# A change to a kernel

A Trainium2 kernel in raw Bass. Each change is traced through the code before it is run; then its result is given, and at the end why.

## The inputs

From the reference program:

~~~python
kernel_name = 'mk_macaron_d1_jaxref_r8_4bf8b1'
~~~

The reference program's inputs, by name, type and shape:

~~~text
L0_attn_x: float32 [4, 512, 256]
L0_attn_Wq: float32 [256, 256]
L0_attn_bq: float32 [256]
L0_attn_Wk: float32 [256, 256]
L0_attn_bk: float32 [256]
L0_attn_Wv: float32 [256, 256]
L0_attn_bv: float32 [256]
L0_attn_Wo: float32 [256, 256]
L0_attn_bo: float32 [256]
L0_ffn_Wg: float32 [8, 256, 256]
L0_ffn_Wu: float32 [8, 256, 256]
L0_ffn_Wd: float32 [8, 256, 256]
L0_ffn_Wr: float32 [256, 8]
L0_ffn_temperature: float32 [1]
~~~

## The kernel

This version passes the check below. Parts that the changes do not touch are left out, as marked.

~~~python
import concourse.bass as bass
from concourse import mybir
from contextlib import ExitStack
F32 = mybir.dt.float32
F32R = mybir.dt.float32r
BF16 = mybir.dt.bfloat16
I32 = mybir.dt.int32
ALU = mybir.AluOpType
ACT = mybir.ActivationFunctionType
AX = mybir.AxisListType
P = 128
BATCH, T, D = 4, 512, 256
E, F = 8, 256
H = 16
HD = D // H
KT = D // P
FT = F // P
NT = BATCH * T // P
QT = T // P
EPS = 1e-5
GOLD = 0.36787944117144233
LOWER = 0.21231792754821915
UPPER = 0.5
MASKED = -1.0e30
RSQRT_SEED = float(0x5F3759DF)
CB = E * FT
NBLOCK = 2 * BATCH
NCH = NBLOCK * CB
# ... lines 29 to 35 stand in the diff
HM = P // HD
Q_PARTS = (0, 0, 0, 1, 1, 2)
K_PARTS = (0, 1, 2, 0, 1, 0)
KROWS = len(Q_PARTS) * HD
SROWS = KROWS + 2
LAYOUT = [[(0, 0, 0)], [(1, 0, 0)], [(0, 1, 0), (0, 3, 384)], [(1, 1, 0), (1, 3, 384)],
          [(0, 2, 0), (1, 2, 256)]]
WHERE = {(h, j): (k, c) for k, row in enumerate(LAYOUT) for h, j, c in row}
PB = len(LAYOUT)
# ... lines 45 to 51 stand in the diff
    return ap.bitcast(F32)
class Chain:
    def __init__(self, eng, sem):
        self.eng, self.sem, self.count = eng, sem, 0
    def __call__(self, ins):
# ... lines 57 to 150 stand in the diff
        def sb(name, shape, dt=F32):
            return ctx.enter_context(nc.sbuf_tensor(name, shape, dt))
        def sem(name):
            return ctx.enter_context(nc.semaphore(name))
        def bank(name):
# ... lines 156 to 169 stand in the diff
        wd = [sb(f"wd{i}", [P, FT, 2 * D], F32R) for i in range(NWD)]
        wa = sb("wa", [P, 4, KT, 2 * D], F32R)
        wr = sb("wr", [P, KT, 2 * E], F32R)
        temp = sb("temp", [P, 1])
# ... lines 174 to 183 stand in the diff
        rev = sb("rev", [P, QT, E])
# ... lines 185 to 188 left out
        rstd = sb("rstd", [P, NT])
# ... lines 190 to 197 left out
        wb = [sb(f"wb{i}", [P, T]) for i in range(NWB)]
        wt = sb("wt", [QT * E, P])
        z = sb("z", [P, QT, E])
        th = sb("th", [P, QT, E])
# ... lines 202 to 210 stand in the diff
        top = sb("top", [P, QT])
        sums = sb("sums", [P, 4, QT])
        wts = sb("wts", [P, E, QT])
        q_st = sb("q_st", [P, NST, GH, T], BF16)
        k_st = sb("k_st", [P, NST, GH, T], BF16)
        probs_at = nc.sbuf_base
# ... lines 217 to 219 left out
        mx = [sb(f"mx{i}", [P, GH * QT]) for i in range(2)]
# ... lines 221 to 238 stand in the diff
        wts_dram = dram("wts_rows", (NBLOCK, E, QT, P), F32)
        wd_dram = dram("wd_parts", (E, P, FT * 2 * D), F32)
        qk_dram = dram("qk_parts", (BATCH, 2 * KT, 3, P, T), BF16)
        x_in = [sem(f"x_in{b}") for b in range(BATCH)]
# ... lines 243 to 250 stand in the diff
        wb_ld = [sem(f"wb_ld{i}") for i in range(NWB)]
# ... lines 252 to 259 left out
        ra_full = sem("ra_full")
# ... lines 261 to 265 left out
        nd_done = sem("nd_done")
        te_done = sem("te_done")
# ... lines 268 to 276 left out
        qk_st = [sem(f"qk_st{i}") for i in range(2)]
        st_ld = [sem(f"st_ld{i}") for i in range(NST)]
# ... lines 279 to 284 left out
        def full(it):
            return USE[it] + 1
        def rbank(it):
            return ra[USE[it] % NA]
        def emptied(it):
            return ra_free[USE[it] % NA], USE[it] // NA + 1
        def loads_of(n, ring, first):
            return sum(1 for k in range(first, n + 1) if k % ring == n % ring)
        with nc.Block() as block:
            @block.tensor
            def _(pe):
# ... lines 296 to 303 stand in the diff
                        if USE[it] >= NA:
                            pe.wait_ge(ra_free[USE[it] % NA], USE[it] // NA)
                    if kind in ("g", "u"):
# ... lines 307 to 309 left out
                        if c == 0:
                            if n % CB == 0 and not s:
# ... lines 312 to 318 stand in the diff
                        w_hi, w_lo = wgu_hi[:, e, c, col:col + P], wgu_lo[:, e, c, col:col + P]
# ... lines 320 to 322 left out
                        if c == KT - 1:
                            last.then_inc(gu_full, 1)
                    if kind == "d":
                        n, i = it[1:]
                        q, k, m, f = n // CB, n % CB, n // FT, n % FT
# ... lines 328 to 334 stand in the diff
                                pe.wait_ge(x_done, 2 * q)
                        w_hi, w_lo = wd[m % NWD][:, f, 0:D], wd[m % NWD][:, f, D:2 * D]
# ... lines 337 to 343 left out
                    if kind in ("xt", "x"):
# ... lines 345 to 353 left out
                        last.then_inc(ra_full, 1)
                    if kind == "z":
# ... lines 356 to 362 stand in the diff
                                mm(b_, xt_hi[q % 2][:, c, tok], wr[:, c, :], start=c == 0, stop=False)
                                last = mm(b_, xt_lo[q % 2][:, c, tok], wr[:, c, :], start=False, stop=c == KT - 1)
                        last.then_inc(ra_full, 1)
                    if kind == "wt":
                        pe.wait_ge(wts_done, it[1] + 1)
# ... lines 368 to 382 stand in the diff
                        hi, lo = (x2_hi, x2_lo) if kind == "v" else (ct_hi[it[2]], ct_lo[it[2]])
                        if kind == "wo":
# ... lines 385 to 391 stand in the diff
                                mm(b_, hi[:, c, tok], w_hi, start=False, stop=False)
                                mm(b_, hi[:, c, tok], w_lo, start=False, stop=False)
                                last = mm(b_, lo[:, c, tok], w_hi, start=False, stop=c == KT - 1)
                        last.then_inc(ra_full, 1)
                    if kind == "max":
# ... lines 397 to 403 stand in the diff
                        G = it[1] * GR + it[2]
                        pe.wait_ge(*emptied(("max", it[1], it[2], GH * QT - 1)))
                        transpose(o[0:GH * QT, 0:P], mx[G % 2][:, :]).then_inc(ra_full, 1)
# ... lines 407 to 412 stand in the diff
                            hh = 2 * pr + hp
                            last = mm(o[:, c:c + T - j * P], k_st[0:SROWS, G % NST, hh, j * P:(j + 1) * P],
                                      q_st[0:SROWS, G % NST, hh, j * P:T], start=True, stop=True)
                        last.then_inc(ra_full, 1)
# ... lines 417 to 442 left out
            def _(act):
                act.dma_start(stage_r[:, :, :], A["Wr"].rearrange("(k p) e -> p k e", p=P)).then_inc(small_in, 16)
                act.dma_start(temp[:, :], A["temp"]).then_inc(small_in, 16)
# ... lines 446 to 477 stand in the diff
                        act.wait_ge(stage_in[i], 48 * ((E + k) // NSTAGE) + 32)
# ... lines 479 to 485 stand in the diff
                            act.wait_ge(st_done, it[1] + 1)
# ... lines 487 to 493 left out
                    if kind == "xt":
                        q, m = it[1:]
                        nc.scalar.activation(xt_hi[q % 2][:, :, m * HT:(m + 1) * HT],
                                             o[:, :].rearrange("p (c t) -> p c t", c=KT),
                                             ACT.Copy).then_inc(xhi_done, 1)
                    if kind == "route" and it[2] == 0:
                        act.wait_ge(*emptied(("z", it[1])))
                        act.wait_ge(rows_done, 2)
# ... lines 502 to 510 stand in the diff
                            act.wait_ge(w_st, 16 * q)
                        nc.scalar.activation(wt[:, :], o[0:QT * E, 0:P], ACT.Copy).then_inc(freed, 1)
# ... lines 513 to 519 left out
                    if kind == "hi":
# ... lines 521 to 523 left out
                            act.wait_ge(down_done, n - NHT + 1)
# ... lines 525 to 543 stand in the diff
                        b, f, u = it[1:]
                        k = b * 8 + f * 4 + u
                        act.wait_ge(*emptied(("qk", b, f, u)))
# ... lines 547 to 553 stand in the diff
                                                   o[:, :].rearrange("p (i h c) -> p i h c", i=2, c=HD), ACT.Copy)
                        ins.then_inc(freed, 1)
                    if kind == "mt":
                        G = it[1] * GR + it[2]
# ... lines 558 to 564 stand in the diff
                            act.dma_start(q_st[KROWS + c:KROWS + c + 1, G % NST, :, :].rearrange("a h t -> a (h t)"),
# ... lines 566 to 574 stand in the diff
                        nc.scalar.activation(probs[:, r // PB, r % PB, :], o[:, :], ACT.Exp,
                                             scale=HD ** -0.5).then_inc(freed, 1)
                    if kind == "pv":
                        b, g = it[1:]
                        if b + g > 0:
                            act.wait_ge(ra_full, full(("t1", b, g - 1) if g else ("t1", b - 1, GR - 1)))
# ... lines 581 to 586 stand in the diff
            def _(dve):
                link = Chain(dve, own)
                a3 = (slice(None),) * 3
                def wide(ap):
                    return ap.unsqueeze(2).to_broadcast([P, QT, E])
# ... lines 592 to 614 left out
                def best(vals):
# ... lines 616 to 618 left out
                    link(nc.vector.tensor_reduce(out=top[:, :], in_=eq[a3], axis=AX.X, op=ALU.max))
# ... lines 620 to 633 stand in the diff
                        link(nc.vector.scalar_tensor_tensor(out=second[a3], in0=pick[a3], scalar=MASKED, in1=ndist[a3],
                                                            op0=ALU.mult, op1=ALU.add))
                    if k == 2:
                        best(second[a3])
                        link(nc.vector.tensor_tensor(eq[a3], rev[a3], wide(top[:, :]), ALU.is_equal))
# ... lines 639 to 660 stand in the diff
                            dve.wait_ge(ra_full, full(("wt", q - 1)))
# ... lines 662 to 698 stand in the diff
                        if k == 0 and kind == "rstd" and q < BATCH:
# ... lines 700 to 737 left out
                    if kind == "add":
# ... lines 739 to 741 left out
                        for m in range(2):
                            xt = x_res[:, b * QT + 2 * m:b * QT + 2 * m + 2, :].rearrange("p i d -> p (i d)")
                            nc.vector.tensor_tensor(xt, dn[m][:, :], xt, ALU.add).then_inc(x_done, 1)
# ... lines 745 to 752 stand in the diff
                        dve.wait_ge(qk_h, k + 1)
# ... lines 754 to 758 left out
                    if kind == "ql":
# ... lines 760 to 762 left out
                        nc.vector.tensor_tensor(parts[k % 2][:, 2, :], rest[:, :], parts[k % 2][:, 1, :],
                                                ALU.subtract).then_inc(qk_l, 1)
# ... lines 765 to 770 stand in the diff
                                                       accum_out=mx[(b * GR + g) % 2][:, s:s + 1]).then_inc(freed, 1)
                    if kind == "mt":
                        dve.wait_ge(mh_done, it[1] * GR + it[2] + 1)
# ... lines 774 to 794 left out
            def _(pool):
# ... lines 796 to 809 left out
                assert chain.count == CONSTS
# ... lines 811 to 817 stand in the diff
                        m = n // FT
# ... lines 819 to 822 left out
                    if kind == "exp" and it[3] % PB == PB - 1:
                        pr = it[3] // PB
                        pool.wait_ge(*emptied(it))
                        keep_causal(probs[:, pr, :, 0:P], 5)
                        keep_causal(probs[:, pr, 2:4, 3 * P:4 * P], 2)
# ... lines 828 to 834 stand in the diff
                        sp.dma_start(x_res[:, b * QT:(b + 1) * QT, :],
                                     A["x"][b].rearrange("(i p) d -> p i d", p=P)).then_inc(x_in[b], 16)
                    if kind == "ld":
# ... lines 838 to 858 stand in the diff
                        m = it[1]
                        e = m % E
                        sp.wait_ge(wd_st[e % NWD], 16 * (e // NWD + 1))
# ... lines 862 to 883 left out
                    if kind == "st":
                        b, g = it[1:]
                        G, m = b * GR + g, g // 2
                        for i in range(2):
# ... lines 888 to 899 stand in the diff
                        sp.wait_ge(x_done, 2 * q + 2)
# ... lines 901 to 933 left out
~~~

## The check

Each version is built for the chip and then run in the instruction-level simulator with its race detector on. The run must end, and the outputs must be finite and agree with the reference within bounds. A version can fail by a data race, a semaphore race, a deadlock, NaN or inf, wrong values, a read of memory that it has not written, or a refusal by the build. The simulator fills memory that was never written with NaN and refuses most reads of bytes that still belong to an earlier tile. The race detector takes semaphore waits and drains, with what follows from them, as order. Queue order serves between TensorE's matmuls and transposes, except in the row-tile case below; on another engine it does not order a compute instruction's write after an earlier compute instruction's read, whatever the distance. It also counts as data races, when nothing orders them, two engines on one PSUM bank and 32-partition quadrant, reads included; two matmuls from different row tiles of one tiling mode into one bank and quadrant; and two Pool instructions in which different Q7 cores both read or both write the same 16 partitions, the cores being counted from each operand's start partition. A wait on an engine's compute instruction covers its earlier compute instructions. Most reads of SBUF or PSUM bytes last written under another tensor's name are refused, padding included.

## Change 1, to the kernel above

~~~diff
--- before.py
+++ after.py
@@ -29,7 +29,7 @@
 LAG = 2
 NG, NA = 3, 3
 NHID, NHT = 3, 2
-NWB, NWD, NSTAGE, NST = 3, 3, 3, 3
+NWB, NWD, NSTAGE, NST = 2, 2, 3, 3
 GH = 4
 GR = H // GH
 HT = T // 2
@@ -45,7 +45,6 @@
 GB = 2 * PB
 MASKS = 3
 CONSTS = 9
-AHEAD = 7
 ROUTE_PIECES = 5
 RSTD_PIECES = 4
 def f32(ap):
@@ -57,94 +56,102 @@
         self.count += 1
         ins.then_inc(self.sem, 1)
         self.eng.wait_ge(self.sem, self.count)
-def attention_items(b):
-    s = [(("arstd", b, k), 1.0) for k in range(RSTD_PIECES)] + [(("aln", b, 0), 1.2), (("aln", b, 1), 1.2)]
-    for f in range(2):
-        s += [(("x", b, f), 3.0)]
-        for u in range(4):
-            s += [(("qk", b, f, u), 1.6), (("ql", b, f, u), 0.9)]
-            if f == 1 and u == 1:
-                s += [(("st", b, 0), 0.0), (("st", b, 1), 0.0)]
-            if f == 1 and u == 3:
-                s += [(("st", b, 2), 0.0)]
-        s += [(("v", b, f), 2.0)]
-    s += [(("gap",), 4.0)]
-    s += [(("max", b, 0, k), 1.0) for k in range(GH * QT)]
-    for g in range(GR):
-        nxt = [(("max", b, g + 1, k), 0.8) for k in range(GH * QT)] if g + 1 < GR else []
-        fill = nxt[:AHEAD] if nxt else [(("gap",), 0.8)] * AHEAD
-        nxt = nxt[AHEAD:]
-        s += [(("mt", b, g), 1.0)] + fill[:3]
-        s += [(("pv", b, g - 1), 2.5)] if g else []
-        s += [(("st", b, 3), 0.0)] if g == 1 else []
-        s += fill[3:5] + ([(("t1", b, g - 1), 1.2)] if g else []) + fill[5:]
-        for r in range(GB):
-            s += [(("exp", b, g, r), 1.0)] + nxt[:1]
-            nxt = nxt[1:]
-    s += [(("gap",), 3.0), (("pv", b, GR - 1), 4.0), (("t1", b, GR - 1), 3.0)]
-    s += [(("t2", b, 0), 1.5), (("t2", b, 1), 1.5), (("wo", b, 0), 2.5), (("wo", b, 1), 2.5)]
-    return s
-def prep_items(q):
-    s = [(("rstd", q, k), 0.25 * k) for k in range(RSTD_PIECES)]
-    s += [(("ln", q, 0), 1.1), (("ln", q, 1), 1.3), (("xt", q, 0), 1.7), (("xt", q, 1), 2.1), (("z", q), 2.7)]
-    s += [(("route", q, k), 3.2 + 0.5 * k) for k in range(ROUTE_PIECES)]
-    return s + [(("wt", q), 5.9)]
+M0, PERIOD = 27.1, 4.64
 def schedule():
     at = []
     def put(t, *items):
         at.extend((t, it) for it in items)
     for n in range(NCH):
         put(n, ("g", n, 0))
-        put(n + 0.17, ("g", n, 1), ("t", n))
+        put(n + 0.17, ("g", n, 1))
+        put(n + 0.18, ("t", n))
         put(n + 0.34, ("u", n, 0))
-        put(n + 0.50, ("u", n, 1), ("h", n))
+        put(n + 0.50, ("u", n, 1))
+        put(n + 0.51, ("h", n))
         for i in range(QT):
             put(n + LAG + 0.66 + 0.08 * i, ("d", n, i))
-        put(n + 1.19, ("hi", n))
-        put(n + 1.7, ("lo", n))
+        put(n + 0.85, ("hi", n))
+        put(n + 1.5, ("lo", n))
     for q in range(NBLOCK):
-        put(CB * (q + 1) + LAG - 1 + 0.94, ("add", q))
+        put(CB * (q + 1) + LAG - 1 + 0.95, ("add", q))
     for e in range(E):
         put(2 * e - 7.5 if e else -20, ("ld", e))
         put(2 * e - 3.0 if e else -8.6, ("sg", e))
-        put(2 * e - 2.02 if e else -8.0, ("sd", e))
-        put(2 * e - 1.9, ("wds", e))
+        put(2 * e + 0.05 if e >= NWD else 2 * e - 2.02, ("sd", e))
+        put(2 * e + 0.2, ("wds", e))
     for k in range(2):
-        put(2 * (E + k) - 7.5, ("la", k))
-        put(2 * (E + k) - 3.0, ("sa", k))
-    put(-21, ("ldx", 0))
-    put(-6.0, ("ldx", 1))
-    put(-1.0, ("ldx", 2))
-    put(3.0, ("ldx", 3))
+        put(2 * (E + k) - 5.5, ("la", k))
+        put(2 * (E + k) - 1.0, ("sa", k))
+    for b, t in enumerate((-21, -6.0, -1.0, 3.0)):
+        put(t, ("ldx", b))
+    wt_at = {0: 1.15}
+    put(-9.4, ("small",))
+    put(-9.3, ("ln", 0, 0), ("ln", 0, 1))
+    put(-9.2, ("xt", 0, 0), ("xt", 0, 1))
+    put(-8.3, ("z", 0))
+    put(1.15, ("wt", 0))
     for k in range(RSTD_PIECES):
         put(-9.5, ("rstd", 0, k))
-    put(-9.4, ("ln", 0, 0), ("ln", 0, 1))
-    put(-9.3, ("xt", 0, 0), ("xt", 0, 1))
-    put(-8.3, ("z", 0))
     for k in range(ROUTE_PIECES):
         put(-7.9 + 0.1 * k, ("route", 0, k))
-    put(1.15, ("wt", 0))
-    wt_at = {0: 1.15}
     for q in range(1, NBLOCK):
-        start = CB * (q - 1) + {6: 7.5, 7: 7.8}.get(q, 4.0)
-        for it, dt in prep_items(q):
-            put(start + dt, it)
-        wt_at[q] = start + 5.9
-    for n in range(NBLOCK * E):
-        put(max(2 * n - 4.0, wt_at[n // E] + 0.05), ("wb", n))
-        if n >= E:
-            put(2 * n - 2.04, ("wdl", n))
-    first, span = 17.95, 21.4
+        start = CB * (q - 1) + {7: 7.8}.get(q, 5.0)
+        for k in range(RSTD_PIECES):
+            put(start + 0.25 * k, ("rstd", q, k))
+        put(start + 1.2, ("ln", q, 0))
+        put(start + 1.4, ("ln", q, 1))
+        put(start + 2.0, ("xt", q, 0))
+        put(start + 2.4, ("xt", q, 1))
+        put(start + 3.0, ("z", q))
+        for k in range(ROUTE_PIECES):
+            put(start + 3.75 + 0.35 * k, ("route", q, k))
+        wt_at[q] = start + 5.8
+        put(wt_at[q], ("wt", q))
+    for m in range(NBLOCK * E):
+        put(max(2 * m - 1.7, wt_at[m // E] + 0.35), ("wb", m))
+        if m >= E:
+            put(2 * m + 0.1, ("wdl", m))
     for b in range(BATCH):
-        items = attention_items(b)
-        total = sum(w for _, w in items)
-        done = 0.0
-        for it, w in items:
-            put(first + span * (b + done / total) + 0.005, it)
-            done += w
-    order = [it for _, it in sorted(at, key=lambda x: x[0]) if it[0] != "gap"]
-    assert len(set(order)) == len(order)
-    return order
+        meet = [M0 + PERIOD * (b * GR + g) for g in range(GR + 1)]
+        head = meet[0] - (10.2 if b else 7.65)
+        for k in range(RSTD_PIECES):
+            put(head - 1.5 + 0.25 * k, ("arstd", b, k))
+        put(head - 0.4, ("aln", b, 0))
+        put(head - 0.2, ("aln", b, 1))
+        for f in range(2):
+            put(head + 2.3 * f, ("x", b, f))
+            for u in range(4):
+                put(head + 2.3 * f + 0.5 + 0.4 * u, ("qk", b, f, u))
+                put(head + 2.3 * f + 0.7 + 0.4 * u, ("ql", b, f, u))
+        for f in range(2):
+            put(meet[0] + 1.0 + 0.5 * f if b else head + 4.4 + 0.5 * f, ("v", b, f))
+        for g in range(GR):
+            loads = (head + 3.9, head + 4.0, head + 4.7, meet[2] - 1.5)
+            put(max(loads[g], meet[g - 1] - 1.5 if g else 0), ("st", b, g))
+            for k in range(GH * QT):
+                put(meet[g] - PERIOD + 0.15 + 0.27 * k if b + g else meet[0] - 2.1 + 0.115 * k, ("max", b, g, k))
+            put(meet[g], ("mt", b, g))
+            put(meet[g] + 0.35, ("mx", b, g))
+            for r in range(GB):
+                put(meet[g] + 1.1 + 0.33 * r, ("exp", b, g, r))
+            put(meet[g + 1] + 0.45, ("pv", b, g))
+            put(meet[g + 1] + 1.3, ("t1", b, g))
+        for p in range(2):
+            put(meet[GR] + 2.4 + 0.2 * p, ("t2", b, p))
+            put(meet[GR] + 3.0 + 0.5 * p, ("wo", b, p))
+    assert len({it for _, it in at}) == len(at)
+    return at
+DELAY = {
+    "act": {"t": 0.19, "hi": 0.34, "xt": 0.12, "x": 0.12, "route": -0.25, "wt": 0.08, "qk": 0.14, "ql": 0.16, "v": 0.45,
+            "max": 0.0, "mt": 0.08, "exp": 0.06, "pv": 0.48, "t2": 0.12},
+    "dve": {"t": 0.32, "h": 0.19, "add": 0.07, "xt": 0.25, "x": 0.25, "z": 0.38, "qk": 0.26, "ql": 0.26, "max": 0.05,
+            "mt": 0.2, "t1": 0.12, "t2": 0.24, "wo": 0.4},
+    "pool": {"exp": 0.2},
+    "sp": {"wt": 0.2, "ql": 0.4, "add": 0.3},
+}
+def order_of(at, engine):
+    late = DELAY.get(engine, {})
+    return [it for _, it in sorted(((t + late.get(it[0], 0.0), it) for t, it in at), key=lambda x: x[0])]
 RING = ("xt", "z", "wt", "x", "qk", "v", "max", "mt", "exp", "pv", "t1", "t2", "wo")
 def build(nc, A, out):
     with ExitStack() as ctx:
@@ -156,14 +163,16 @@
             return ctx.enter_context(nc.psum_tensor(name, [P, 512], F32))
         def dram(name, shape, dt):
             return nc.dram_tensor(name, shape, dt, kind="Internal").ap()
-        ORDER = schedule()
-        USE = {it: k for k, it in enumerate(it for it in ORDER if it[0] in RING)}
+        at = schedule()
+        PE_ORDER, ACT_ORDER, DVE_ORDER, POOL_ORDER, SP_ORDER = (
+            order_of(at, e) for e in ("pe", "act", "dve", "pool", "sp"))
+        USE = {it: k for k, it in enumerate(it for it in PE_ORDER if it[0] in RING)}
         XN_BEFORE, latest = {}, {}
-        for it in ORDER:
-            if it[0] in ("ln", "aln") and it[2] in latest:
-                XN_BEFORE[it] = latest[it[2]]
-            if it[0] in ("xt", "x"):
-                latest[it[2]] = it
+        for it in ACT_ORDER:
+            if it[0] in ("ln", "aln"):
+                if it[2] in latest:
+                    XN_BEFORE[it] = latest[it[2]]
+                latest[it[2]] = ("xt" if it[0] == "ln" else "x",) + it[1:]
         x_res = sb("x_res", [P, NT, D])
         wgu_hi = sb("wgu_hi", [P, E, KT, 2 * F], F32R)
         wgu_lo = sb("wgu_lo", [P, E, KT, 2 * F], F32R)
@@ -174,10 +183,7 @@
         half_rt = sb("half_rt", [P, 1])
         bq = sb("bq", [P, KT])
         bk = sb("bk", [P, KT])
-        rows_in = sb("rows_in", [2, 2, D])
-        rows_hi = sb("rows_hi", [2, 2, D], F32R)
         rows = sb("rows", [2, 2, D], F32R)
-        ones_f = sb("ones_f", [2, P])
         ones = sb("ones", [2, P], F32R)
         sel = sb("sel", [2, 1])
         ident = sb("ident", [P, P])
@@ -202,9 +208,7 @@
         inh = sb("inh", [P, QT, E])
         zone = sb("zone", [P, QT, E])
         ndist = sb("ndist", [P, QT, E])
-        texp = sb("texp", [P, 2, QT, E])
-        rnum = sb("rnum", [P, 2, QT, E])
-        rden = sb("rden", [P, 2, QT, E])
+        near = sb("near", [P, 2, QT, E])
         eq = sb("eq", [P, QT, E])
         pick = sb("pick", [P, QT, E])
         second = sb("second", [P, QT, E])
@@ -221,18 +225,21 @@
         mp = sb("mp", [GH * QT, 2, P], BF16)
         cx = sb("cx", [P, T])
         rec = sb("rec", [P, QT * GH])
-        cn_at = nc.sbuf_base
         cn = sb("cn", [P, QT, D])
+        x2_at = nc.sbuf_base
+        x2_hi = sb("x2_hi", [P, KT, T], F32R)
+        x2_lo = sb("x2_lo", [P, KT, T], F32R)
+        parts = [sb(f"parts{i}", [P, 3, HT], BF16) for i in range(2)]
+        rest = sb("rest", [P, HT])
         def over(name, shape, dt, at):
             return nc.alloc_sbuf_tensor_at(name, shape, dt, offset=at)
-        x2_hi = over("x2_hi", [P, KT, HT], F32R, cn_at)
-        x2_lo = over("x2_lo", [P, KT, HT], F32R, cn_at + 2048)
+        ct_hi = [over(f"ct_hi{i}", [P, KT, HT], F32R, x2_at + 2048 * i) for i in range(2)]
+        ct_lo = [over(f"ct_lo{i}", [P, KT, HT], F32R, x2_at + 4096 + 2048 * i) for i in range(2)]
         stage = [over(f"stage{i}", [P, KT, 3 * D], F32, probs_at + 6144 * i) for i in range(NSTAGE)]
-        stage_r = over("stage_r", [P, KT, E], F32, probs_at + 6144 * NSTAGE)
-        parts = [over(f"parts{i}", [P, 3, HT], BF16, probs_at + 1536 * i) for i in range(2)]
-        ct_hi = [over(f"ct_hi{i}", [P, KT, HT], F32R, probs_at + 6144 + 4096 * i) for i in range(2)]
-        ct_lo = [over(f"ct_lo{i}", [P, KT, HT], F32R, probs_at + 8192 + 4096 * i) for i in range(2)]
-        rest = over("rest", [P, HT], F32, probs_at + 3072)
+        stage_r = over("stage_r", [P, KT, E], F32, x2_at + 5120)
+        rows_in = over("rows_in", [2, 2, D], F32, x2_at)
+        rows_hi = over("rows_hi", [2, 2, D], F32R, x2_at + 2048)
+        ones_f = over("ones_f", [2, P], F32, x2_at + 4096)
         gu = [bank(f"gu{i}") for i in range(NG)]
         dn = [bank(f"dn{i}") for i in range(2)]
         ra = [bank(f"ra{i}") for i in range(NA)]
@@ -243,8 +250,14 @@
         small_in = sem("small_in")
         stage_in = [sem(f"stage_in{i}") for i in range(NSTAGE)]
         consts = sem("consts")
-        split_hi = sem("split_hi")
-        split_lo = sem("split_lo")
+        g_hi = sem("g_hi")
+        g_lo = sem("g_lo")
+        d_hi = sem("d_hi")
+        d_lo = sem("d_lo")
+        a_hi = sem("a_hi")
+        a_lo = sem("a_lo")
+        r_hi = sem("r_hi")
+        r_lo = sem("r_lo")
         rows_done = sem("rows_done")
         wd_st = [sem(f"wd_st{i}") for i in range(NWD)]
         wd_ld = [sem(f"wd_ld{i}") for i in range(NWD)]
@@ -296,8 +309,8 @@
                 mm = nc.tensor.matmul
                 def transpose(o, in_):
                     return nc.tensor.transpose(o, in_, ident[:, :])
-                pe.wait_ge(consts, CONSTS)
-                for it in ORDER:
+                pe.wait_ge(consts, 2)
+                for it in PE_ORDER:
                     kind = it[0]
                     if kind in RING:
                         o = rbank(it)
@@ -312,7 +325,7 @@
                                 pe.wait_ge(*emptied(("xt", q, 0)))
                                 pe.wait_ge(*emptied(("xt", q, 1)))
                             if q == 0 and f == 0 and not s:
-                                pe.wait_ge(split_lo, 2 * e + 2)
+                                pe.wait_ge(g_lo, e + 1)
                             if k >= NG:
                                 pe.wait_ge(gu_free, k - NG + 1)
                         b_, col = gu[k % NG][:, :], s * F + f * P
@@ -328,7 +341,7 @@
                         if i == 0:
                             pe.wait_ge(lo_done, n + 1)
                             if f == 0 and q == 0:
-                                pe.wait_ge(split_lo, 2 * m + 3)
+                                pe.wait_ge(d_lo, m + 1)
                             if f == 0 and q > 0:
                                 pe.wait_ge(wd_ld[m % NWD], 16 * loads_of(m, NWD, E))
                             if k == 0 and q > 0:
@@ -356,7 +369,7 @@
                         q = it[1]
                         pe.wait_ge(*emptied(("xt", q, 0)))
                         pe.wait_ge(*emptied(("xt", q, 1)))
-                        pe.wait_ge(split_lo, 1)
+                        pe.wait_ge(r_lo, 1)
                         for i in range(QT):
                             b_, tok = o[:, i * 2 * E:(i + 1) * 2 * E], slice(i * P, (i + 1) * P)
                             for c in range(KT):
@@ -368,15 +381,15 @@
                         transpose(o[0:QT * E, 0:P], wts[:, :, :].rearrange("p e i -> p (e i)")).then_inc(ra_full, 1)
                     if kind == "qk":
                         b, f, u = it[1:]
-                        m, w = u // 2, u % 2
+                        m, w, tok = u // 2, u % 2, slice(f * HT, (f + 1) * HT)
                         if u == 0:
                             pe.wait_ge(*emptied(("x", b, f)))
-                            pe.wait_ge(split_lo, 1 + 2 * E + 2)
+                            pe.wait_ge(a_lo, 2)
                         for c in range(KT):
                             w_hi, w_lo = (wa[:, w, c, s * D + m * P:s * D + (m + 1) * P] for s in range(2))
-                            mm(o[:, 0:HT], w_hi, x2_hi[:, c, :], start=c == 0, stop=False)
-                            mm(o[:, 0:HT], w_hi, x2_lo[:, c, :], start=False, stop=False)
-                            last = mm(o[:, 0:HT], w_lo, x2_hi[:, c, :], start=False, stop=c == KT - 1)
+                            mm(o[:, 0:HT], w_hi, x2_hi[:, c, tok], start=c == 0, stop=False)
+                            mm(o[:, 0:HT], w_hi, x2_lo[:, c, tok], start=False, stop=False)
+                            last = mm(o[:, 0:HT], w_lo, x2_hi[:, c, tok], start=False, stop=c == KT - 1)
                         last.then_inc(ra_full, 1)
                     if kind in ("v", "wo"):
                         w = 2 if kind == "v" else 3
@@ -385,7 +398,8 @@
                             pe.wait_ge(*emptied(("t2",) + it[1:]))
                         pe.wait_ge(rows_done, 2)
                         for i in range(2):
-                            b_, tok = o[:, i * D:(i + 1) * D], slice(i * P, (i + 1) * P)
+                            first = it[2] * HT if kind == "v" else 0
+                            b_, tok = o[:, i * D:(i + 1) * D], slice(first + i * P, first + (i + 1) * P)
                             mm(b_, ones[:, :], rows[:, w - 2, :], start=True, stop=False)
                             for c in range(KT):
                                 w_hi, w_lo = wa[:, w, c, 0:D], wa[:, w, c, D:2 * D]
@@ -397,7 +411,7 @@
                         b, g, s = it[1:]
                         G, hh, i = b * GR + g, s // QT, s % QT
                         if s == 0:
-                            pe.wait_ge(st_ld[G % NST], 32 * len(Q_PARTS) * (G // NST + 1))
+                            pe.wait_ge(st_ld[G % NST], 16 * 6 * (G // NST + 1))
                         mm(o[:, 0:(i + 1) * P], q_st[0:KROWS, G % NST, hh, i * P:(i + 1) * P],
                            k_st[0:KROWS, G % NST, hh, 0:(i + 1) * P], start=True, stop=True).then_inc(ra_full, 1)
                     if kind == "mt":
@@ -407,6 +421,8 @@
                     if kind == "exp":
                         b, g, r = it[1:]
                         G, pr = b * GR + g, r // PB
+                        if r == 0 and G == 0:
+                            pe.wait_ge(consts, CONSTS)
                         if r == 0:
                             pe.wait_ge(mx_ld[G % NST], 32 * (G // NST + 1))
                         for hp, j, c in LAYOUT[r % PB]:
@@ -446,32 +462,33 @@
                 act.dma_start(bq[:, :], A["bq"]).then_inc(small_in, 16)
                 act.dma_start(bk[:, :], A["bk"]).then_inc(small_in, 16)
                 act.dma_start(rows_in[:, :, :], A["rows"]).then_inc(small_in, 16)
-                act.wait_ge(small_in, 80)
-                nc.scalar.activation(wr[:, :, 0:E], stage_r[:, :, :], ACT.Copy).then_inc(split_hi, 1)
-                nc.scalar.activation(rows_hi[:, :, :], rows_in[:, :, :], ACT.Copy).then_inc(split_hi, 1)
-                act.wait_ge(consts, CONSTS)
-                nc.scalar.activation(ones[:, :], ones_f[:, :], ACT.Copy).then_inc(rows_done, 1)
                 def normalise(dst, t):
                     return nc.scalar.activation(dst, x_res[:, t, :], ACT.Identity, scale=rstd[:, t:t + 1],
                                                 bias=shift[:, t:t + 1])
-                for it in ORDER:
+                for it in ACT_ORDER:
                     kind = it[0]
                     if kind in RING:
                         o, freed = rbank(it), ra_free[USE[it] % NA]
                     if kind in ("xt", "wt", "x", "qk", "v", "mt", "exp", "pv", "t2"):
                         act.wait_ge(ra_full, full(it))
+                    if kind == "small":
+                        act.wait_ge(small_in, 80)
+                        nc.scalar.activation(wr[:, :, 0:E], stage_r[:, :, :], ACT.Copy).then_inc(r_hi, 1)
+                        nc.scalar.activation(rows_hi[:, :, :], rows_in[:, :, :], ACT.Copy).then_inc(r_hi, 1)
+                        act.wait_ge(consts, 3)
+                        nc.scalar.activation(ones[:, :], ones_f[:, :], ACT.Copy).then_inc(rows_done, 1)
                     if kind == "sg":
                         e = it[1]
                         act.wait_ge(stage_in[e % NSTAGE], 48 * (e // NSTAGE + 1))
                         nc.scalar.activation(wgu_hi[:, e, :, :], stage[e % NSTAGE][:, :, 0:2 * F],
-                                             ACT.Copy).then_inc(split_hi, 1)
+                                             ACT.Copy).then_inc(g_hi, 1)
                     if kind == "sd":
                         e = it[1]
                         if e >= NWD:
                             act.wait_ge(down_done, FT * (e - NWD + 1))
                             act.wait_ge(wd_st[e % NWD], 16 * (e // NWD))
                         nc.scalar.activation(wd[e % NWD][:, :, 0:D], stage[e % NSTAGE][:, :, 2 * F:2 * F + D],
-                                             ACT.Copy).then_inc(split_hi, 1)
+                                             ACT.Copy).then_inc(d_hi, 1)
                     if kind == "sa":
                         k = it[1]
                         i = (E + k) % NSTAGE
@@ -479,7 +496,7 @@
                         for w in range(2):
                             ins = nc.scalar.activation(wa[:, 2 * k + w, :, 0:D], stage[i][:, :, w * D:(w + 1) * D],
                                                        ACT.Copy)
-                        ins.then_inc(split_hi, 1)
+                        ins.then_inc(a_hi, 1)
                     if kind in ("ln", "aln"):
                         b, m = it[1] % BATCH, it[2]
                         if kind == "ln":
@@ -502,9 +519,8 @@
                         nc.scalar.activation(th[:, :, :], z[:, :, :], ACT.Tanh, scale=half_rt[:, 0:1]).then_inc(th_done, 1)
                     if kind == "route" and it[2] == 1:
                         act.wait_ge(nd_done, it[1] + 1)
-                        nc.scalar.activation(texp[:, 0, :, :], ndist[:, :, :], ACT.Tanh, scale=5.0)
-                        nc.scalar.activation(texp[:, 1, :, :], ndist[:, :, :], ACT.Tanh,
-                                             scale=1.0 / 0.6).then_inc(te_done, 1)
+                        nc.scalar.activation(near[:, 0, :, :], ndist[:, :, :], ACT.Exp, scale=1.0 / 0.1)
+                        nc.scalar.activation(near[:, 1, :, :], ndist[:, :, :], ACT.Exp, scale=1.0 / 0.3).then_inc(te_done, 1)
                     if kind == "wt":
                         q = it[1]
                         if q > 0:
@@ -525,19 +541,15 @@
                         nc.scalar.activation(ht_hi[n % NHT][:, :], hid[n % NHID][:, :], ACT.Copy).then_inc(hi_done, 1)
                     if kind == "x":
                         b, f = it[1:]
-                        if f == 1:
-                            act.wait_ge(ra_full, full(("v", b, 0)))
-                        if f == 0 and b > 0:
-                            act.wait_ge(ra_full, full(("t2", b - 1, 1)))
-                        nc.scalar.activation(x2_hi[:, :, :], o[:, :].rearrange("p (c t) -> p c t", c=KT),
+                        if f == 0 and b > 1:
+                            act.wait_ge(ra_full, full(("wo", b - 2, 1)))
+                        nc.scalar.activation(x2_hi[:, :, f * HT:(f + 1) * HT], o[:, :].rearrange("p (c t) -> p c t", c=KT),
                                              ACT.Copy).then_inc(x2hi_done, 1)
                     if kind == "qk":
                         b, f, u = it[1:]
                         k, bias = b * 8 + f * 4 + u, (bq, bk)[u % 2]
                         if k >= 2:
                             act.wait_ge(qk_st[k % 2], 16 * (k // 2))
-                        if b > 0 and f == 0 and u < 2:
-                            act.wait_ge(ra_full, full(("pv", b - 1, GR - 1)))
                         nc.scalar.activation(parts[k % 2][:, 0, :], o[:, 0:HT], ACT.Identity,
                                              bias=bias[:, u // 2:u // 2 + 1]).then_inc(qk_h, 1)
                     if kind == "ql":
@@ -547,7 +559,7 @@
                         nc.scalar.activation(parts[k % 2][:, 1, :], rest[:, :], ACT.Copy).then_inc(qk_m, 1)
                     if kind == "v":
                         b, f = it[1:]
-                        act.wait_ge(consts, CONSTS)
+                        act.wait_ge(consts, 8)
                         if b > 0:
                             act.wait_ge(ra_full, full(("pv", b - 1, GR - 1)))
                         ins = nc.scalar.activation(vf[:, 2 * f:2 * f + 2, :, 0:HD],
@@ -558,7 +570,9 @@
                         if G > 0:
                             act.wait_ge(mx_ld[(G - 1) % NST], 32 * ((G - 1) // NST + 1))
                         nc.scalar.activation(mp[:, 0, :], o[0:GH * QT, 0:P], ACT.Copy).then_inc(mh_done, 1)
-                        act.wait_ge(*emptied(it))
+                    if kind == "mx":
+                        G = it[1] * GR + it[2]
+                        act.wait_ge(*emptied(("mt",) + it[1:]))
                         if G >= NST:
                             act.wait_ge(ra_full, full(("exp", (G - NST) // GR, (G - NST) % GR, GB - 1)))
                         for c in range(2):
@@ -566,9 +580,6 @@
                                           mp[:, c, :]).then_inc(mx_ld[G % NST], 16)
                     if kind == "exp":
                         b, g, r = it[1:]
-                        if r == 0 and g == 0:
-                            for i in range(2):
-                                act.wait_ge(qk_st[i], 16 * (4 * b + 4))
                         if r == 0 and b + g > 0:
                             prev = ("pv", b, g - 1) if g else ("pv", b - 1, GR - 1)
                             act.wait_ge(ra_full, full(prev))
@@ -581,6 +592,8 @@
                         nc.scalar.activation(cx[:, :], o[:, :], ACT.Copy).then_inc(freed, 1)
                     if kind == "t2":
                         b, p = it[1:]
+                        if p == 0 and b + 1 < BATCH:
+                            act.wait_ge(ra_full, full(("v", b + 1, 1)))
                         nc.scalar.activation(ct_hi[p][:, :, :], o[:, :].rearrange("p (c t) -> p c t", c=KT),
                                              ACT.Copy).then_inc(chi_done, 1)
             @block.vector
@@ -620,14 +633,12 @@
                 def route_piece(q, k):
                     if k == 0:
                         dve.wait_ge(th_done, q + 1)
-                        link(nc.vector.tensor_scalar(inh[a3], th[a3], 0.5, 0.5, ALU.mult, ALU.add))
-                        link(nc.vector.tensor_scalar(zone[a3], inh[a3], UPPER, None, ALU.is_le))
-                        link(nc.vector.scalar_tensor_tensor(out=zone[a3], in0=inh[a3], scalar=LOWER, in1=zone[a3],
-                                                            op0=ALU.is_ge, op1=ALU.mult))
-                        link(nc.vector.tensor_scalar(inh[a3], inh[a3], GOLD, None, ALU.subtract))
+                        nc.vector.tensor_scalar(inh[a3], th[a3], 0.5, 0.5 - GOLD, ALU.mult, ALU.add)
+                        link(nc.vector.tensor_scalar(zone[a3], th[a3], 2.0 * UPPER - 1.0, None, ALU.is_le))
                         nc.vector.scalar_tensor_tensor(out=ndist[a3], in0=inh[a3], scalar=-1.0, in1=inh[a3],
                                                        op0=ALU.mult, op1=ALU.min).then_inc(nd_done, 1)
-                        dve.wait_ge(nd_done, q + 1)
+                        link(nc.vector.scalar_tensor_tensor(out=zone[a3], in0=th[a3], scalar=2.0 * LOWER - 1.0, in1=zone[a3],
+                                                            op0=ALU.is_ge, op1=ALU.mult))
                     if k == 1:
                         best(ndist[a3])
                         link(nc.vector.tensor_tensor(pick[a3], rev[a3], wide(top[:, :]), ALU.is_equal))
@@ -639,22 +650,15 @@
                         link(nc.vector.tensor_tensor(pick[a3], pick[a3], eq[a3], ALU.add))
                     if k == 3:
                         dve.wait_ge(te_done, q + 1)
-                        nc.vector.tensor_scalar(rnum[:, :, :, :], texp[:, :, :, :], 1.0, None, ALU.add)
-                        link(nc.vector.tensor_scalar(rden[:, :, :, :], texp[:, :, :, :], -1.0, 1.0, ALU.mult, ALU.add))
-                        link(nc.vector.reciprocal(rden[:, :, :, :], rden[:, :, :, :]))
-                        link(nc.vector.tensor_tensor(rnum[:, :, :, :], rnum[:, :, :, :], rden[:, :, :, :], ALU.mult))
-                        nc.vector.tensor_tensor(zone[a3], rnum[:, 0, :, :], zone[a3], ALU.mult)
-                        link(nc.vector.tensor_tensor(pick[a3], rnum[:, 1, :, :], pick[a3], ALU.mult))
-                        nc.vector.tensor_reduce(out=sums[:, 0, :], in_=zone[a3], axis=AX.X, op=ALU.add)
-                        link(nc.vector.tensor_reduce(out=sums[:, 1, :], in_=pick[a3], axis=AX.X, op=ALU.add))
+                        nc.vector.tensor_tensor(near[:, 0, :, :], near[:, 0, :, :], zone[a3], ALU.mult)
+                        link(nc.vector.tensor_tensor(near[:, 1, :, :], near[:, 1, :, :], pick[a3], ALU.mult))
+                        link(nc.vector.tensor_reduce(out=sums[:, 0:2, :], in_=near[:, :, :, :], axis=AX.X, op=ALU.add))
+                        link(nc.vector.tensor_scalar(sums[:, 2, :], sums[:, 0, :], 1e-8, None, ALU.is_lt))
                     if k == 4:
-                        link(nc.vector.tensor_scalar(sums[:, 1, :], sums[:, 1, :], 1e-8, None, ALU.max))
-                        link(nc.vector.reciprocal(sums[:, 1, :], sums[:, 1, :]))
-                        link(nc.vector.scalar_tensor_tensor(out=sums[:, 2, :], in0=sums[:, 0, :], scalar=1e-8,
-                                                            in1=sums[:, 1, :], op0=ALU.is_lt, op1=ALU.mult))
-                        link(nc.vector.tensor_tensor(pick[a3], pick[a3], wide(sums[:, 2, :]), ALU.mult))
-                        link(nc.vector.tensor_tensor(zone[a3], zone[a3], pick[a3], ALU.add))
-                        link(nc.vector.tensor_reduce(out=sums[:, 3, :], in_=zone[a3], axis=AX.X, op=ALU.add))
+                        nc.vector.tensor_tensor(pick[a3], near[:, 1, :, :], wide(sums[:, 2, :]), ALU.mult)
+                        link(nc.vector.tensor_tensor(sums[:, 3, :], sums[:, 1, :], sums[:, 2, :], ALU.mult))
+                        nc.vector.tensor_tensor(zone[a3], near[:, 0, :, :], pick[a3], ALU.add)
+                        link(nc.vector.tensor_tensor(sums[:, 3, :], sums[:, 3, :], sums[:, 0, :], ALU.add))
                         link(nc.vector.tensor_scalar(sums[:, 3, :], sums[:, 3, :], 1e-8, None, ALU.max))
                         link(nc.vector.reciprocal(sums[:, 3, :], sums[:, 3, :]))
                         if q > 0:
@@ -662,37 +666,38 @@
                         nc.vector.scalar_tensor_tensor(out=wts[:, :, :].rearrange("p e i -> p i e"), in0=zone[a3],
                                                        scalar=0.25, in1=wide(sums[:, 3, :]), op0=ALU.mult,
                                                        op1=ALU.mult).then_inc(wts_done, 1)
-                dve.wait_ge(split_hi, 1)
-                nc.vector.tensor_tensor(wr[:, :, E:2 * E], stage_r[:, :, :], f32(wr[:, :, 0:E]),
-                                        ALU.subtract).then_inc(split_lo, 1)
-                dve.wait_ge(split_hi, 2)
-                dve.wait_ge(consts, CONSTS)
-                link(nc.vector.scalar_tensor_tensor(out=rows[:, :, :], in0=f32(rows_hi[:, :, :]), scalar=sel[:, 0:1],
-                                                    in1=rows_in[:, :, :], op0=ALU.mult, op1=ALU.add))
-                link(nc.vector.reciprocal(half_rt[:, :], temp[:, :]))
-                nc.vector.tensor_scalar(half_rt[:, :], half_rt[:, :], 0.5, None, ALU.mult).then_inc(rows_done, 1)
-                for it in ORDER:
+                for it in DVE_ORDER:
                     kind = it[0]
                     if kind in RING:
                         o, freed = rbank(it), ra_free[USE[it] % NA]
+                    if kind == "small":
+                        dve.wait_ge(r_hi, 1)
+                        nc.vector.tensor_tensor(wr[:, :, E:2 * E], stage_r[:, :, :], f32(wr[:, :, 0:E]),
+                                                ALU.subtract).then_inc(r_lo, 1)
+                        dve.wait_ge(r_hi, 2)
+                        dve.wait_ge(consts, 5)
+                        link(nc.vector.scalar_tensor_tensor(out=rows[:, :, :], in0=f32(rows_hi[:, :, :]), scalar=sel[:, 0:1],
+                                                            in1=rows_in[:, :, :], op0=ALU.mult, op1=ALU.add))
+                        link(nc.vector.reciprocal(half_rt[:, :], temp[:, :]))
+                        nc.vector.tensor_scalar(half_rt[:, :], half_rt[:, :], 0.5, None, ALU.mult).then_inc(rows_done, 1)
                     if kind == "sg":
                         e = it[1]
-                        dve.wait_ge(split_hi, 2 * e + 3)
+                        dve.wait_ge(g_hi, e + 1)
                         nc.vector.tensor_tensor(wgu_lo[:, e, :, :], stage[e % NSTAGE][:, :, 0:2 * F],
-                                                f32(wgu_hi[:, e, :, :]), ALU.subtract).then_inc(split_lo, 1)
+                                                f32(wgu_hi[:, e, :, :]), ALU.subtract).then_inc(g_lo, 1)
                     if kind == "sd":
                         e = it[1]
-                        dve.wait_ge(split_hi, 2 * e + 4)
+                        dve.wait_ge(d_hi, e + 1)
                         nc.vector.tensor_tensor(wd[e % NWD][:, :, D:2 * D], stage[e % NSTAGE][:, :, 2 * F:2 * F + D],
-                                                f32(wd[e % NWD][:, :, 0:D]), ALU.subtract).then_inc(split_lo, 1)
+                                                f32(wd[e % NWD][:, :, 0:D]), ALU.subtract).then_inc(d_lo, 1)
                     if kind == "sa":
                         k = it[1]
                         i = (E + k) % NSTAGE
-                        dve.wait_ge(split_hi, 2 * E + 3 + k)
+                        dve.wait_ge(a_hi, k + 1)
                         for w in range(2):
                             ins = nc.vector.tensor_tensor(wa[:, 2 * k + w, :, D:2 * D], stage[i][:, :, w * D:(w + 1) * D],
                                                           f32(wa[:, 2 * k + w, :, 0:D]), ALU.subtract)
-                        ins.then_inc(split_lo, 1)
+                        ins.then_inc(a_lo, 1)
                     if kind in ("rstd", "arstd"):
                         q, k = it[1:]
                         b = q % BATCH
@@ -745,8 +750,9 @@
                     if kind == "x":
                         b, f = it[1:]
                         dve.wait_ge(x2hi_done, 2 * b + f + 1)
-                        nc.vector.tensor_tensor(x2_lo[:, :, :], o[:, :].rearrange("p (c t) -> p c t", c=KT),
-                                                f32(x2_hi[:, :, :]), ALU.subtract).then_inc(freed, 1)
+                        half = slice(f * HT, (f + 1) * HT)
+                        nc.vector.tensor_tensor(x2_lo[:, :, half], o[:, :].rearrange("p (c t) -> p c t", c=KT),
+                                                f32(x2_hi[:, :, half]), ALU.subtract).then_inc(freed, 1)
                     if kind == "qk":
                         b, f, u = it[1:]
                         k, bias = b * 8 + f * 4 + u, (bq, bk)[u % 2]
@@ -765,6 +771,8 @@
                     if kind == "max":
                         b, g, s = it[1:]
                         w = (s % QT + 1) * P
+                        if b + g + s == 0:
+                            dve.wait_ge(consts, 7)
                         dve.wait_ge(ra_full, full(it))
                         nc.vector.tensor_tensor_reduce(out=junk[:, USE[it] % NA, 0:w], in0=o[:, 0:w], in1=mask[:, T - w:T], scale=1.0,
                                                        scalar=-3.0e38, op0=ALU.add, op1=ALU.max,
@@ -811,7 +819,7 @@
                 def keep_causal(view, n):
                     nc.gpsimd.affine_select(out=view, in_=view, compare_op=ALU.is_ge, fill=0.0, base=0,
                                             pattern=[[0, n], [1, P]], channel_multiplier=-1).then_inc(mk_done, 1)
-                for it in ORDER:
+                for it in POOL_ORDER:
                     kind = it[0]
                     if kind == "hi":
                         n = it[1]
@@ -828,7 +836,7 @@
                         keep_causal(probs[:, pr, 4:5, 2 * P:3 * P], 1)
             @block.sync
             def _(sp):
-                for it in ORDER:
+                for it in SP_ORDER:
                     kind = it[0]
                     if kind == "ldx":
                         b = it[1]
@@ -838,21 +846,23 @@
                         e = it[1]
                         i = e % NSTAGE
                         if e >= NSTAGE:
-                            sp.wait_ge(split_lo, 2 * (e - NSTAGE) + 3)
+                            sp.wait_ge(g_lo, e - NSTAGE + 1)
+                            sp.wait_ge(d_lo, e - NSTAGE + 1)
                         for w, name in enumerate(("Wg", "Wu", "Wd")):
                             sp.dma_start(stage[i][:, :, w * D:(w + 1) * D],
                                          A[name][e].rearrange("(k p) f -> p k f", p=P)).then_inc(stage_in[i], 16)
                     if kind == "la":
                         k = it[1]
                         i = (E + k) % NSTAGE
-                        sp.wait_ge(split_lo, 2 * (E + k - NSTAGE) + 3)
+                        sp.wait_ge(g_lo, E + k - NSTAGE + 1)
+                        sp.wait_ge(d_lo, E + k - NSTAGE + 1)
                         for w in range(2):
                             sp.dma_start(stage[i][:, :, w * D:(w + 1) * D],
                                          A[("WqT", "WkT", "WvT", "WoT")[2 * k + w]].rearrange("(k p) o -> p k o", p=P)
                                          ).then_inc(stage_in[i], 16)
                     if kind == "wds":
                         e = it[1]
-                        sp.wait_ge(split_lo, 2 * e + 3)
+                        sp.wait_ge(d_lo, e + 1)
                         sp.dma_start(wd_dram[e], f32(wd[e % NWD][:, :, :]).rearrange("p f d -> p (f d)")
                                      ).then_inc(wd_st[e % NWD], 16)
                     if kind == "wdl":
@@ -888,12 +898,14 @@
                             sp.wait_ge(qk_st[i], 16 * (4 * b + 3 + m))
                         if G >= NST:
                             sp.wait_ge(ra_full, full(("exp", (G - NST) // GR, (G - NST) % GR, GB - 1)))
-                        for w, (stack, parts_of) in enumerate(((q_st, Q_PARTS), (k_st, K_PARTS))):
-                            for j, part in enumerate(parts_of):
-                                heads = slice(g % 2 * GH * HD, (g % 2 + 1) * GH * HD)
-                                sp.dma_start(stack[j * HD:(j + 1) * HD, G % NST, :, :],
-                                             qk_dram[b, 2 * m + w, part][heads, :].rearrange("(h f) t -> f h t", f=HD)
-                                             ).then_inc(st_ld[G % NST], 16)
+                        heads = slice(g % 2 * GH * HD, (g % 2 + 1) * GH * HD)
+                        for w, stack in enumerate((q_st, k_st)):
+                            src = qk_dram[b, 2 * m + w][:, heads, :].rearrange("c (h f) t -> c f h t", f=HD)
+                            for first, count in ((0, 3), (3, 2), (5, 1)):
+                                part = (src[first // 3 + first // 5:first // 3 + first // 5 + 1].to_broadcast([count, HD, GH, T])
+                                        if w == 0 else src[0:count])
+                                sp.dma_start(stack[first * HD:(first + count) * HD, G % NST, :, :]
+                                             .rearrange("(c f) h t -> c f h t", f=HD), part).then_inc(st_ld[G % NST], 16)
                     if kind == "add" and it[1] >= BATCH:
                         q = it[1]
                         b = q % BATCH
~~~

### Trace

**Step 1. The hunks in order.**
- NWB and NWD go 3→2 (rings `wb`, `wd`). AHEAD is removed.
- `attention_items` and `prep_items` are replaced by direct times with M0 = 27.1 and PERIOD = 4.64. `DELAY` and `order_of` give each engine its own order.
- `USE` is numbered from PE_ORDER, and `XN_BEFORE` from ACT_ORDER.
- `rows_in`, `rows_hi`, `ones_f` and `stage_r` move onto the bytes of x2. `texp`, `rnum` and `rden` become `near`.
- `x2_hi`/`x2_lo` become full T. `parts` and `rest` get their own space, and `ct_*` overlay x2.
- `split_hi`/`split_lo` become g, d, a and r pairs.
- PE: consts wait 2, new split waits, qk and v token slices, max wait 16*6, consts wait at exp.
- ACT: item `small`, Exp for `near`, x and t2 waits, `mx` split from `mt`, removed `qk_st` waits.
- DVE: route arithmetic, `small`, new split waits, x halves, consts wait at max. Pool: new order.
- SP: new split waits, and 6 stack loads per `st` instead of 12.

**Step 2. Does space grow?** Added are x2 8192, parts 3072, rest 1024 and near 256, so 12544. Removed are wb 2048, wd 4096, rows_in 2048, rows_hi 2048, ones_f 512 and three 256s, so 11520. Growth is 1024 bytes per partition. The total cannot be formed from the printed lines, and no refusal shows.

**Step 3. Are the overlays on x2 ordered?** `rows_in` takes 0..2047, `rows_hi` 2048..4095, `ones_f` 4096..4607 and `stage_r` 5120..5183. DVE reads them in `small` at -9.4. ACT writes `x2_hi` only after `act.wait_ge(ra_full, full(it))`, and that transpose depends on DVE statistics issued after `small`.
For `ct`: v(b+1,1) is at meet+1.5 and t2(b) at meet+2.4, and ACT waits `full(("v", b + 1, 1))`. x(b+2) comes at meet+8.36, after wo at +3.5, under `full(("wo", b - 2, 1))`. Closed by those waits.

**Step 4. Split semaphores.** `g_lo` counts e+1 per `sg`, and the PE waits `g_lo, e + 1`. `d_lo` and `a_lo` match likewise. `a_lo` 2 stands before the first qk, so stage is fully read before `probs` is written. For la k=0, `E + k - NSTAGE + 1` = 6, so `sg` 5 and `sd` 5 have finished. `sd` 5 is at 10.05 and la 0 at 10.5. Closed.

**Step 5. Consts thresholds 2, 3, 5, 7, 8, 9.** The Pool lines that set the order are left out. The chain of nine is unchanged, and nothing printed contradicts the thresholds.

**Step 6. Stack loads.** Six DMAs of 16 give 96 = `16 * 6`. For Q the part is first//3 + first//5 = 0, 1, 2 repeated 3, 2, 1 times, which is Q_PARTS. For K, `src[0:count]` gives 0,1,2 / 0,1 / 0, which is K_PARTS. The destination is `"(c f) h t -> c f h t"` on SBUF: dim 0 steps 16 partitions and dim 1 steps one. The Trainium skill's DMA page warns that an SBUF-side pattern whose non-leading dim steps partitions mis-addresses on the chip. Here c and f are adjacent and could merge to a single step of one row. Whether that merge is done is not printed, so this stays open as a risk.

**Step 7. Route arithmetic.** (e^2a form) (1+tanh 5d)/(1−tanh 5d) = exp(10d), and `scale=1.0 / 0.1` is 10. For the second, 2/0.6 = 1/0.3. `zone` on th uses 2·UPPER−1 and 2·LOWER−1, equivalent to the bounds on inh. But `inh` is written by an unlinked `tensor_scalar`, then read after a link on the following op. A wait on an instruction covers earlier ones, so the read is ordered. The sum with weight `sums[2]` now uses a 1e-8 test without dividing by `sums[1]`. The previous code multiplied by 1/max(sums1, 1e-8) in that fallback. The final normalisation cancels that factor unless sums1 is tiny, and the nearest distances keep it sizeable.

**Step 8. Ring inversions.** An engine must not handle use u+3 before u.
- At meet+3.0 the PE order is wo0 3.00, exp6 3.08, max11 3.12, max12 3.39, exp7 3.41, wo1 3.50. max12 shares the slot of wo0. DVE keys are max11 3.17, wo0 3.40, max12 3.44, so wo0 goes first.
- For v1 at 1.5 (ACT 1.95) the exp at 1.76 (ACT 1.82) goes ahead. Only the max near 1.50 may lie between, so it is at most u+2.

No cycle is found there.

**Step 9. Do the per-engine orders keep producers before consumers on one engine?** DVE does both `add` and `arstd`. `put(CB * (q + 1) + LAG - 1 + 0.95, ("add", q))` for q = 0 gives 16 + 2 − 1 + 0.95 = 17.95, and the DVE delay `"add": 0.07` makes it 18.02. `head` for b = 0 is 27.1 − 7.65 = 19.45, and `put(head - 1.5 + 0.25 * k, ("arstd", b, k))` gives 17.95 for k = 0. DELAY["dve"] has no "arstd", so its key stays 17.95. The DVE order is therefore arstd(0,0) at 17.95, add(0) at 18.02, arstd(0,1) at 18.20.
For b = 1: meet[0] = 45.66 and head = 35.46, so arstd(1,0) is at 33.96 against add(1) at 33.95 + 0.07 = 34.02, again inverted. For b = 2 it is 52.52 against 50.02, the right way round; b = 3 likewise.
Before the change, one ORDER put `add` at 17.94 and `arstd` at 17.955, so the sum came first.

**Step 10. What does the inversion cause?** `add` writes x_res by `nc.vector.tensor_tensor(xt, dn[m][:, :], xt, ALU.add).then_inc(x_done, 1)`, and the attention norm must read the summed x. The k = 0 branch holds the first-read wait: `if k == 0 and kind == "rstd" and q < BATCH:` guards only the first-norm case, so the piece starts reading x at k = 0. The body after it is left out.
A DVE read right after an unlinked DVE write needs a wait or an explicit drain, since the VectorE page says the automatic per-op DRAIN does not make a same-engine read-after-write safe. The passing code ran arstd immediately after `add`, so a wait on x_done of 2 for b = 0 is the natural content.
With that wait, DVE stands at arstd(0,0) for increments that only its own later `add(0)` makes. PE then stops at its `pe.wait_ge(x_done, 2 * q)`, and the rest stop behind it. Without that wait, piece 0 takes its statistics from x before the first feed-forward, and values are wrong. No schedule changes the DVE order.

**Step 11. Weighing.** The inversion of arstd and `add` is fixed by the printed numbers and is met at batch 0. A hang is the likelier form, wrong values the second. The partition-split DMA of step 6 is only possible and comes later. The forecast is a deadlock on the vector queue, with the reservation that the body of the statistics piece is not printed.

Verdict before the run: it deadlocks (chance of passing: 20 in 100).

### Result

The version was refused by the build.

~~~text
AssertionError: Cannot rearrange SBTensorHandle or PSumTensorHandle across different partitions
  line 943, in kernel: build(nc, A, out)
  line 837, in build: @block.sync
  line 908, in _: .rearrange("(c f) h t -> c f h t", f=HD), part).then_inc(st_ld[G % NST], 16)
~~~

## Trying a fix

The message names a rearrange at line 908: the new `st` code splits an SBUF slice's partition dimension into `(c f)`, which an SBuf handle refuses. A repair needs one 16-row block per DMA, so twelve increments of 16, and a matching wait. Keeping three-part sources would need this split.

Orders behind it also form cycles. Step 9's `arstd` precedes `add`; `rstd` 6 and 7 (85, 103.8) precede `wo` on the vector queue (86.68, 105.24). There `max` 11 (39.55) precedes `xt(3,1)` (39.65), three uses older, and `max` 14 precedes `z(3)`. `ln(4,1)` likely waits for `x(2,1)`, issued after `xt(4,1)`; `hi(0)` (1.19) precedes `wt(0)` (1.23) on ACT though its weights likely come from it. Times and delays cure these.

~~~diff
--- before.py
+++ after.py
@@ -90,5 +90,5 @@
     put(-9.2, ("xt", 0, 0), ("xt", 0, 1))
     put(-8.3, ("z", 0))
-    put(1.15, ("wt", 0))
+    put(0.9, ("wt", 0))
     for k in range(RSTD_PIECES):
         put(-9.5, ("rstd", 0, k))
@@ -96,5 +96,5 @@
         put(-7.9 + 0.1 * k, ("route", 0, k))
     for q in range(1, NBLOCK):
-        start = CB * (q - 1) + {7: 7.8}.get(q, 5.0)
+        start = CB * (q - 1) + {3: 6.5, 4: 8.5, 6: 7.0, 7: 9.4}.get(q, 5.0)
         for k in range(RSTD_PIECES):
             put(start + 0.25 * k, ("rstd", q, k))
@@ -145,5 +145,5 @@
     "act": {"t": 0.19, "hi": 0.34, "xt": 0.12, "x": 0.12, "route": -0.25, "wt": 0.08, "qk": 0.14, "ql": 0.16, "v": 0.45,
             "max": 0.0, "mt": 0.08, "exp": 0.06, "pv": 0.48, "t2": 0.12},
-    "dve": {"t": 0.32, "h": 0.19, "add": 0.07, "xt": 0.25, "x": 0.25, "z": 0.38, "qk": 0.26, "ql": 0.26, "max": 0.05,
+    "dve": {"t": 0.32, "h": 0.19, "add": 0.07, "arstd": 0.1, "xt": 0.25, "x": 0.25, "z": 0.2, "qk": 0.26, "ql": 0.26, "max": 0.05,
             "mt": 0.2, "t1": 0.12, "t2": 0.24, "wo": 0.4},
     "pool": {"exp": 0.2},
@@ -412,5 +412,5 @@
                         G, hh, i = b * GR + g, s // QT, s % QT
                         if s == 0:
-                            pe.wait_ge(st_ld[G % NST], 16 * 6 * (G // NST + 1))
+                            pe.wait_ge(st_ld[G % NST], 32 * len(Q_PARTS) * (G // NST + 1))
                         mm(o[:, 0:(i + 1) * P], q_st[0:KROWS, G % NST, hh, i * P:(i + 1) * P],
                            k_st[0:KROWS, G % NST, hh, 0:(i + 1) * P], start=True, stop=True).then_inc(ra_full, 1)
@@ -900,11 +900,9 @@
                             sp.wait_ge(ra_full, full(("exp", (G - NST) // GR, (G - NST) % GR, GB - 1)))
                         heads = slice(g % 2 * GH * HD, (g % 2 + 1) * GH * HD)
-                        for w, stack in enumerate((q_st, k_st)):
-                            src = qk_dram[b, 2 * m + w][:, heads, :].rearrange("c (h f) t -> c f h t", f=HD)
-                            for first, count in ((0, 3), (3, 2), (5, 1)):
-                                part = (src[first // 3 + first // 5:first // 3 + first // 5 + 1].to_broadcast([count, HD, GH, T])
-                                        if w == 0 else src[0:count])
-                                sp.dma_start(stack[first * HD:(first + count) * HD, G % NST, :, :]
-                                             .rearrange("(c f) h t -> c f h t", f=HD), part).then_inc(st_ld[G % NST], 16)
+                        for w, (stack, parts_of) in enumerate(((q_st, Q_PARTS), (k_st, K_PARTS))):
+                            for j, part in enumerate(parts_of):
+                                sp.dma_start(stack[j * HD:(j + 1) * HD, G % NST, :, :],
+                                             qk_dram[b, 2 * m + w, part][heads, :].rearrange("(h f) t -> f h t", f=HD)
+                                             ).then_inc(st_ld[G % NST], 16)
                     if kind == "add" and it[1] >= BATCH:
                         q = it[1]
~~~

Twelve plain slices of 16 rows carry no partition split, and 12 times 16 equals the restored wait. The vector queue now has `arstd(0,0)` at 18.05 after `add(0)` at 18.02, `rstd` 6 and 7 at 87.0 and 105.4 after `wo`, and `z` 0.2 behind its transfer. Left-out waits may close another cycle among the separate orders, and the 1024 added bytes per partition or the lower consts thresholds may still fail. A pass is about even. Chance of passing: 50 in 100.

The patched version passed the check.

The run confirms that the version now builds, fits and passes; it was not run on a chip. The patch cures the split and gives up six loads for twelve. No run tested the times and delays alone: their hangs rest on left-out waits, which the text before the patch flags for only two pairs. That text also goes too far in saying that a repair needs one 16-row block per DMA and that three-part sources would need the split: blocking on the DRAM side alone was not tried, and no printed line rules it out. In "`z` 0.2 behind its transfer" the 0.2 runs from the TensorE item `z`, not a transfer.

## Why change 1 failed

The build stops in the sync block at the new stack load. In `stack[first * HD:(first + count) * HD, G % NST, :, :]` the leading dim is partitions. With `first` 0 and `count` 3 it covers 3 × 16 = 48 of them, and the rearrange would make it [3, 16, 4, 512], with f as a second dim that steps partitions. The trip is likely the first, on `q_st`.

The deciding rule comes from the message: an SBUF handle's partition dim may not be split. The Trainium skill's SBUF page supports it: an operand takes its partitions from dim 0 alone. Its DMA page says that a pattern of this kind builds; here the handle's rearrange refused it first.

Before the change each part went to its own 16 rows, `stack[j * HD:(j + 1) * HD, G % NST, :, :]`, unreshaped, and only the DRAM source was rearranged. No SBUF partition dim was split.

On a chip. The build refuses this version, so no program exists and nothing reaches a chip.

The trace in hindsight. Step 6 reached the right operand, but closed on "c and f are adjacent and could merge to a single step of one row" and left it "open as a risk". It assumed the view would be built. Asking which dim holds partitions in `"(c f) h t -> c f h t"` points to the refusal. The kernel's other printed SBUF rearranges, such as `"a h t -> a (h t)"`, keep the leading dim whole. Step 11 then ranked this as "only possible and comes later", although a builder refusal precedes any run.

The inversion of steps 9 and 10 recounts correctly: arstd(0,0) at 17.95 against `add` at 18.02. Whether it hangs or gives wrong values was not run. In the patched version the delay of 0.1 puts arstd(0,0) at 18.05.

Step 8 sampled two places of the ring, too few for its "No cycle is found there" to clear the whole schedule. After xt(3,1) at 39.40 the PE order has an `exp` and a `qk` at 39.46 and a `max` at 39.50, the third use on. The vector keys are 39.55 for that `max` and 39.65 for the `xt`. That is the inversion the step was looking for, if DVE frees the `xt` bank, which is likely but rests on left-out lines.

Step 3's "DVE reads them" is wrong for `ones_f`: ACT reads it in `small`, by `nc.scalar.activation(ones[:, :], ones_f[:, :], ACT.Copy)`. Its bytes lie under `x2_lo`, which DVE writes only after a wait on ACT's later `x2hi_done`, so the step's conclusion stands.

To carry over. When a change merges several loads into one by reshaping an SBUF operand, check that the rearrange leaves the partition dim whole; do the blocking on the DRAM side or with separate loads. Weigh such a builder rule before any fault that needs a run.
